# A change to a kernel

A Trainium2 kernel in raw Bass for eight cores. Each change is traced through the code before it is run; then its result is given, and at the end why.

## The inputs

From the reference program:

~~~python
kernel_name = 'mk_adaln_d1_jaxref_1024_43c8be'
def setup_inputs(seed: int = 0):
    np.random.seed(seed)
    _w = jnp.asarray
    def _L0_attn_setup():
        import jax, jax.numpy as jnp
        import numpy as np
        D_MODEL, N_HEADS, N_KV, HEAD_DIM, D_LAT = (1024, 8, 2, 128, 32)
        N_REP = N_HEADS // N_KV
        B, T = (2, 2048)
        key = jax.random.key(seed)
        ks = jax.random.split(key, 8)
        s = lambda fan_in: 1.0 / np.sqrt(fan_in)
        return {'x': jax.random.normal(ks[0], (B, T, D_MODEL), jnp.float32), 'wq': jax.random.normal(ks[1], (D_MODEL, N_HEADS * HEAD_DIM), jnp.float32) * s(D_MODEL), 'wk_down': jax.random.normal(ks[2], (D_MODEL, N_KV * D_LAT), jnp.float32) * s(D_MODEL), 'wv_down': jax.random.normal(ks[3], (D_MODEL, N_KV * D_LAT), jnp.float32) * s(D_MODEL), 'wk_up': jax.random.normal(ks[4], (D_LAT, HEAD_DIM), jnp.float32) * s(D_LAT), 'wv_up': jax.random.normal(ks[5], (D_LAT, HEAD_DIM), jnp.float32) * s(D_LAT), 'wo': jax.random.normal(ks[6], (N_HEADS * HEAD_DIM, D_MODEL), jnp.float32) * s(N_HEADS * HEAD_DIM)}
    _L0_attn_in = _L0_attn_setup()
    def _L0_ffn_setup():
        import jax, jax.numpy as jnp
        import numpy as np
        TOP_K = 2
        key = jax.random.key(seed)
        ks = jax.random.split(key, 8)
        B, T, D, H, E = (2, 2048, 1024, 512, 8)
        s = 1.0 / np.sqrt(D)
        return {'x': jax.random.normal(ks[0], (B, T, D), dtype=jnp.float32), 'W_g': jax.random.normal(ks[1], (D, E), dtype=jnp.float32) * s, 'W_gate': jax.random.normal(ks[2], (E, D, H), dtype=jnp.float32) * s, 'W_up': jax.random.normal(ks[3], (E, D, H), dtype=jnp.float32) * s, 'W_down': jax.random.normal(ks[4], (E, H, D), dtype=jnp.float32) * (1.0 / np.sqrt(H)), 'W_shared_gate': jax.random.normal(ks[5], (D, H), dtype=jnp.float32) * s, 'W_shared_up': jax.random.normal(ks[6], (D, H), dtype=jnp.float32) * s, 'W_shared_down': jax.random.normal(ks[7], (H, D), dtype=jnp.float32) * (1.0 / np.sqrt(H))}
    _L0_ffn_in = _L0_ffn_setup()
    _L0_c = _w((lambda *s: np.random.randn(*s).astype(np.float32) * 0.05)(8, 1024))
    _L0_wmod = _w((lambda *s: np.random.randn(*s).astype(np.float32) * 0.05)(1024, 6 * 1024) * (1024 ** -0.5))
    _d = {
        "L0_attn_x": _L0_attn_in["x"],
        "L0_attn_wq": _L0_attn_in["wq"],
        "L0_attn_wk_down": _L0_attn_in["wk_down"],
        "L0_attn_wv_down": _L0_attn_in["wv_down"],
        "L0_attn_wk_up": _L0_attn_in["wk_up"],
        "L0_attn_wv_up": _L0_attn_in["wv_up"],
        "L0_attn_wo": _L0_attn_in["wo"],
        "L0_ffn_W_g": _L0_ffn_in["W_g"],
        "L0_ffn_W_gate": _L0_ffn_in["W_gate"],
        "L0_ffn_W_up": _L0_ffn_in["W_up"],
        "L0_ffn_W_down": _L0_ffn_in["W_down"],
        "L0_ffn_W_shared_gate": _L0_ffn_in["W_shared_gate"],
        "L0_ffn_W_shared_up": _L0_ffn_in["W_shared_up"],
        "L0_ffn_W_shared_down": _L0_ffn_in["W_shared_down"],
        "L0_c": _L0_c,
        "L0_wmod": _L0_wmod,
    }
    _x0 = _d["L0_attn_x"]
    _d["L0_attn_x"] = jax.random.normal(jax.random.fold_in(jax.random.key(seed), 1), (8, 2048, 1024), dtype=_x0.dtype)
    del _x0
    return _d
~~~

## The kernel

This version passes the check below. Parts that the changes do not touch are left out, as marked.

~~~python
import numpy as np
import ml_dtypes
from contextlib import ExitStack
import concourse.bass as bass
import concourse.mybir as mybir
from concourse.bass_utils import run_bass_kernel_spmd
F32 = mybir.dt.float32
BF16 = mybir.dt.bfloat16
AX = mybir.AxisListType.X
ALU = mybir.AluOpType
ACT = mybir.ActivationFunctionType
T = 2048
D = 1024
NQT = T // 128
NDC = D // 128
LAT = 32
E = 8
NE = E + 1
HE = 512
# ... lines 20 to 23 left out
NXR = 8
# ... lines 25 to 31 stand in the diff
def units_to(c):
    return sum(4 * (4 * b + 4) for b in range(c))
# ... lines 34 to 37 left out
def phys(e):
    return 0 if e == E else (e + 1) % 8
def prep_rows(c):
    s = [("st", i) for i in range(4 * c, 4 * c + 4)] + [("rs", c)]
    return s + [("n1", i) for i in range(4 * c, 4 * c + 4)]
# ... lines 43 to 49 left out
    return s
# ... lines 51 to 63 stand in the diff
    for n, u in enumerate(units):
# ... lines 65 to 69 left out
def weave(main, extra):
    s, k = [], 0
    for n, x in enumerate(main):
        s.append(x)
        is_open = x[0] == "pj" and x[3] < 3
        while k < len(extra) * (n + 1) // len(main) and not (is_open and extra[k][0] in ("mr", "wo")):
            s.append(extra[k])
            k += 1
    return s + extra[k:]
def with_weights(s, w):
    return spread(s, w) if w else s
def loads(pages, experts):
    return [("w", e, k) for k in pages for e in experts if not (e == E and k >= 16)]
def attention(c):
    s = []
    for u in range(units_to(c), units_to(c + 1)):
        s.append(("u", u))
        for back in (3,):
            v = u - back
            if v >= 0 and UNITS[v][2] == 4 * UNITS[v][0] + 3:
                s.append(("nz", UNITS[v][0], UNITS[v][1]))
    return s
def merge(units, pieces):
    heads = []
    for x in units:
        if x[0] == "u":
            heads.append([x])
        else:
            heads[-1].append(x)
    s, k = [], 0
    for n, h in enumerate(heads):
        s += h
        upto = len(pieces) * (n + 1) // len(heads)
# ... lines 103 to 136 stand in the diff
    s = [("ml", 0), ("ml", 1)] + [("lx", i) for i in range(8)] + [("ml", 2)] + [("lx", i) for i in range(8, 12)]
    s += [("ml", 3)] + [("lx", i) for i in range(12, 16)] + [("ml", 4), ("ml", 5)]
    s += [("ma", 0, 0), ("wup", 0)] + [("ma", 0, k) for k in range(1, 8)]
    for dc in range(NDC + 1):
# ... lines 141 to 146 left out
    rows = [[("mr", m, 0), ("mr", m, 1)] for m in range(6)]
# ... lines 148 to 210 stand in the diff
                for k in range(1, 4):
                    at[x[:3] + (k,)] = at[x]
    return at
def build_program():
# ... lines 215 to 221 left out
    dwo = nc.dram_tensor("wo", [D, D], F32, kind="ExternalInput")
    dwg = nc.dram_tensor("w_g", [D, E], F32, kind="ExternalInput")
    dwgate = nc.dram_tensor("w_gate", [E, D, HE], F32, kind="ExternalInput")
    dwup = nc.dram_tensor("w_up", [E, D, HE], F32, kind="ExternalInput")
    dwdown = nc.dram_tensor("w_down", [E, HE, D], F32, kind="ExternalInput")
    dwsg = nc.dram_tensor("w_sg", [D, HE], F32, kind="ExternalInput")
    dwsu = nc.dram_tensor("w_su", [D, HE], F32, kind="ExternalInput")
# ... lines 229 to 231 left out
    d_h2 = nc.dram_tensor("h2_rows", [T, D], BF16, kind="Internal")
    dy = nc.dram_tensor("y", [T + 128, D], F32, kind="ExternalOutput")
# ... lines 234 to 253 left out
    with ctx:
        def sb(name, shape, dt):
            return nc.alloc_sbuf_tensor(name, shape, dt)
        def sem(name):
            return ctx.enter_context(nc.semaphore(name))
        base, _top = nc.bump_sbuf(220800)
        def at(name, shape, dt, off):
            return nc.alloc_sbuf_tensor_at(name, shape, dt, offset=base + off)
        w_k = [at("w_%d" % k, [128, 8, 512], BF16, 8192 * k) for k in range(24)]
        def low(name, shape, dt, page, off=0):
            return at(name, shape, dt, 8192 * page + off)
        def high(name, shape, dt, page, off=0):
            return at(name, shape, dt, 8192 * page + 4096 + off)
        wm = low("wm", [128, 8, 2 * D], F32, 0)
        xr = low("xr", [128, NXR, 2 * D], F32, 8)
# ... lines 269 to 272 left out
        ones32 = high("ones32", [128, 128], F32, 3, 2048)
# ... lines 274 to 280 stand in the diff
        wkv_bf = high("wkv_bf", [128, NDC, 128], BF16, 9)
# ... lines 282 to 297 left out
        rfac = high("rfac", [128, 512], F32, 13, 2048)
# ... lines 299 to 305 stand in the diff
        wg_bf = high("wg_bf", [128, NDC, 8], BF16, 23, 2560)
# ... lines 307 to 314 stand in the diff
        r_v = high("r_v", [128, NT, E], F32, 23, 1536)
# ... lines 316 to 318 left out
        gbv = at("gbv", [128, D], BF16, 196608)
        identb = at("identb", [128, 128], BF16, 198656)
# ... lines 321 to 324 left out
        idx_g = at("idx_g", [128, NR], mybir.dt.int32, 199712)
        idx_s = at("idx_s", [128, 2, NR], mybir.dt.int32, 199168)
        w_slot = at("w_slot", [128, NR], F32, 200032)
        w_addr = at("w_addr", [128, NR], mybir.dt.int32, 200192)
        xg = at("xg", [128, 2, D], BF16, 200448)
# ... lines 330 to 333 left out
        yb = at("yb", [128, 2, D], F32, 212736)
# ... lines 335 to 349 left out
        r_pad = high("r_pad", [128, NR], F32, 8, 3008)
# ... lines 351 to 358 stand in the diff
        rr = at("rr", [128, 512], F32, 210688)
        sp = [ctx.enter_context(nc.psum_tensor("sp%d" % i, [128, 2, 512], F32)) for i in range(2)]
        ps = [sp[i // 2][:, i % 2, :] for i in range(4)]
        ps += [ctx.enter_context(nc.psum_tensor("ps%d" % i, [128, 512], F32))[:, :] for i in range(4, 8)]
        psb = [p.bitcast(BF16) for p in ps]
        d_const, d_id, d_c = sem("d_const"), sem("d_id"), sem("d_c")
        d_x = [sem("d_x%d" % k) for k in range(NXR)]
        d_mod = [sem("d_mod%d" % k) for k in range(8)]
        d_wup, d_kd, d_kv = sem("d_wup"), sem("d_kd"), sem("d_kv")
        d_wq = [sem("d_wq%d" % k) for k in range(8)]
# ... lines 369 to 379 stand in the diff
        d_wm = [sem("d_w_" + m) for m in ("gate", "up", "down")]
        d_sc = [sem("d_sc%d" % k) for k in range(2)]
        p_mod, p_wup = sem("p_mod"), sem("p_wup")
        p_wqt, p_wqm, p_wo, p_tr = sem("p_wqt"), sem("p_wqm"), sem("p_wo"), sem("p_tr")
# ... lines 384 to 389 stand in the diff
        v_macc, v_mod, v_wup, v_wo = sem("v_macc"), sem("v_mod"), sem("v_wup"), sem("v_wo")
        v_st, v_hT, v_proj = sem("v_st"), sem("v_hT"), sem("v_proj")
        v_k2, v_knm, v_q2, v_kvb = sem("v_k2"), sem("v_knm"), sem("v_q2"), sem("v_kvb")
# ... lines 393 to 402 stand in the diff
        SCHED = schedule()
        XB = banks(SCHED)
# ... lines 405 to 416 left out
        with nc.Block() as block:
            @block.sync
            def _(sync):
# ... lines 420 to 430 left out
                def load_wsd(n):
# ... lines 432 to 434 left out
                    if n >= 2:
                        sync.wait_ge(g_wsd, n - 1)
                    c, dch = n // 2, n % 2
                    sync.dma_start(out=wsd_in[n % 2][:], in_=dwsd[128 * c:128 * (c + 1), 512 * dch:512 * (dch + 1)]
                                   ).then_inc(d_wsd[n % 2], 16)
# ... lines 440 to 479 stand in the diff
# ... lines 480 to 482 left out
                    elif kind == "lws":
# ... lines 484 to 498 stand in the diff
            @block.gpsimd
            def _(gpsimd):
                gpsimd.dma_start(out=wk_in[:], in_=dwkd.ap().rearrange("(p k) n -> p k n", k=8)).then_inc(d_kd, 16)
                gpsimd.dma_start(out=wv_bf[:], in_=dwvd.ap().rearrange("(p k) n -> p k n", k=8)).then_inc(d_kv, 16)
                gpsimd.dma_start(out=wg_bf[:], in_=dwg.ap().rearrange("(p k) n -> p k n", k=8)).then_inc(d_kv, 16)
# ... lines 504 to 523 left out
                def normalise1(i):
# ... lines 525 to 527 left out
# ... lines 528 to 533 stand in the diff
# ... lines 534 to 536 left out
# ... lines 537 to 561 stand in the diff
                    elif k == 15:
# ... lines 563 to 580 stand in the diff
                    if e == E:
                        done = d_ws
                    elif e == 7:
                        done = d_w7
                    gpsimd.dma_start(out=w_k[k][:, phys(e), :], in_=src).then_inc(done, 16)
                def scale_wsd(n):
# ... lines 587 to 590 left out
                    cols = slice(512 * (n % 2), 512 * (n % 2 + 1))
                    gpsimd.tensor_tensor(w_k[16 + n][:, phys(E), :], wsd_in[n % 2][:], gbv[:, cols],
                                         ALU.mult).then_inc(g_wsd, 1)
                def weight_parts():
                    gpsimd.wait_ge(v_hot, 1)
                    for q in range(4):
                        hot = r_map[q][:, :, 2, :]
                        for k in range(3):
# ... lines 599 to 625 stand in the diff
                    kind, n = item[0], item[1]
# ... lines 627 to 638 left out
                    elif kind == "s_d":
# ... lines 640 to 646 stand in the diff
                freed = {}
                def claim(b):
                    if b in freed:
                        pe.wait_ge(*freed.pop(b))
                def wup():
# ... lines 652 to 756 left out
                def scores(u):
# ... lines 758 to 764 left out
                    for hh in range(2):
                        claim(2 * (u % 2) + hh)
# ... lines 767 to 773 stand in the diff
                        for hh in range(2):
                            t = pe.matmul(sp[u % 2][:, hh, 0:128], identb[:], masked[:], start=False, stop=True,
                                          skip_group_check=True)
                    t.then_inc(p_s, 1)
# ... lines 778 to 814 left out
                def router(i):
                    pe.wait_ge(v_xr, i + 1)
# ... lines 817 to 826 stand in the diff
                    cols = r_sx[:].rearrange("p a b -> p (a b)")
# ... lines 828 to 835 left out
                def slot_map():
# ... lines 837 to 844 left out
                    t.then_inc(p_map, 1)
# ... lines 846 to 865 stand in the diff
# ... lines 866 to 868 left out
                def load_place(t):
                    k = t % 2
                    if w_place[k] is not None:
# ... lines 872 to 890 stand in the diff
                        m = expert_mm(t, ps[0][:, :], xT[t % 2][:, dc, :], dc, dc == 0, dc == NDC - 1)
# ... lines 892 to 898 stand in the diff
                        m = expert_mm(t, ps[1][:, :], xT[t % 2][:, dc, :], 8 + dc, dc == 0, dc == NDC - 1)
                    m.then_inc(p_u, 1)
                    freed[1] = (v_act, t + 1)
                def act_transpose(t):
# ... lines 903 to 908 left out
                    freed[5] = (a_aT, t + 1)
# ... lines 910 to 917 stand in the diff
                        for hc in range(4):
                            m = expert_mm(t, ps[6 + dch][:, :], actT[:, t % 2, hc, :],
                                          16 + 2 * hc + dch, hc == 0, hc == 3)
                        m.then_inc(p_dn, 1)
                        freed[6 + dch] = (v_y, 2 * t + dch + 1)
                for item in SCHED:
# ... lines 924 to 952 left out
                    elif kind == "xr":
# ... lines 954 to 959 stand in the diff
# ... lines 960 to 971 left out
            def _(vec):
# ... lines 973 to 1030 left out
                    vec.tensor_tensor(wo_pk[:, grp, cols], ps[XB[("wo", grp, dch)]], gbv[:, cols], ALU.mult).then_inc(v_wo, 1)
# ... lines 1032 to 1046 left out
                    vec.tensor_scalar(hT_at(dc, 512 * c, 512), psb[XB[("tr", c, q)]][:, 512:1024], ca_col[:, dc:dc + 1],
                                      sa_col[:, dc:dc + 1], ALU.mult, ALU.add).then_inc(v_hT, 1)
# ... lines 1049 to 1104 left out
                def normalise(i):
# ... lines 1106 to 1117 left out
                    vec.wait_ge(v_ln, i + 1)
                    vec.wait_ge(g_rstd, i + 1)
                    vec.scalar_tensor_tensor(h2o[:, i % 2, :], lnt[:], st_mv[:, i, 1:2], sab[:], ALU.mult,
                                             ALU.add).then_inc(v_h2, 1)
                def router_copy(i):
# ... lines 1123 to 1131 stand in the diff
                def per_tile(v):
                    return v[:, :, None].to_broadcast([128, NT, E])
                def top_sub():
                    vec.wait_ge(v_lg, NT)
                    vec.wait_ge(v_h2, NT)
# ... lines 1137 to 1139 left out
                def top_two():
# ... lines 1141 to 1147 left out
                    for k, sel in enumerate((r_s1, r_s2)):
# ... lines 1149 to 1153 left out
                        if k == 0:
                            then(vec.scalar_tensor_tensor(r_p[:], sel[:], -2.0, r_p[:], ALU.mult, ALU.add))
# ... lines 1156 to 1163 stand in the diff
                    then(vec.tensor_tensor(rf, wf, r_hi[:, 0, :], ALU.subtract))
# ... lines 1165 to 1203 left out
                def slot_tables():
# ... lines 1205 to 1221 left out
                    then(vec.tensor_scalar(r_ex[:, 2, :], r_ex[:, 0, :], float(E - 1), 1.0, ALU.min, ALU.add))
# ... lines 1223 to 1228 stand in the diff
                    if t:
# ... lines 1230 to 1252 stand in the diff
                vec.memset(wq_aug[1][:], 0.0).then_inc(v_init, 1)
# ... lines 1254 to 1258 left out
                for item in SCHED:
# ... lines 1260 to 1298 left out
                    elif kind == "s_d":
# ... lines 1300 to 1305 stand in the diff
                        down(n)
            @block.scalar
            def _(act):
# ... lines 1309 to 1394 left out
                def x_copy(t):
                    act.wait_ge(p_xt, t + 1)
                    if t >= 2:
                        act.wait_ge(p_u, t - 1)
                    act.copy(xT[t % 2][:].rearrange("p a b -> p (a b)"), psb[4]).then_inc(a_xt, 1)
                def act_copy(t):
                    act.wait_ge(p_at, t + 1)
# ... lines 1402 to 1413 stand in the diff
# ... lines 1414 to 1425 left out
                    elif kind == "u":
# ... lines 1427 to 1432 stand in the diff
                        hot_rows()
# ... lines 1434 to 1447 left out
    shared = {
        "wq": f32(inputs["L0_attn_wq"]),
        "wk_down": f32(inputs["L0_attn_wk_down"]),
        "wv_down": f32(inputs["L0_attn_wv_down"]),
        "wk_up": f32(inputs["L0_attn_wk_up"]),
        "wv_up": f32(inputs["L0_attn_wv_up"]),
# ... lines 1454 to 1473 left out
~~~

## The check

Each version is built for the chip and then run in the instruction-level simulator with its race detector on. The run must end, and the outputs must be finite and agree with the reference within bounds. A version can fail by a data race, a semaphore race, a deadlock, NaN or inf, wrong values, a read of memory that it has not written, or a refusal by the build. The simulator fills memory that was never written with NaN and refuses most reads of bytes that still belong to an earlier tile.

## Change 1, to the kernel above

~~~diff
--- before.py
+++ after.py
@@ -25,7 +25,7 @@
 NT = T // 128
 NR = 39
 NV = 6
-NX = 4
+NX = 6
 UNITS = [(c, p, j) for c in range(4) for p in range(4) for j in range(4 * c + 4)]
 UNO = {u: n for n, u in enumerate(UNITS)}
 NU = len(UNITS)
@@ -51,13 +51,17 @@
 def post(i):
     ahead = [("ldx", i + 2)] if i + 2 < NT else []
     return [ahead + [("out", i, 0), ("out", i, 1)], [("stat", i)], [("n", i)], [("xr", i)], [("rt", i)]]
-def post_run(tiles):
+def shared(t):
+    return [[("sg", t)], [("su", t)], [("sa", t)], [("sd", t, 0), ("sd", t, 1)]]
+def steps(posts, shares):
     s = []
-    for step in range(2 * len(tiles) + 5):
-        for n, i in enumerate(tiles):
-            k = step - 2 * n
-            if 0 <= k < 5:
-                s += post(i)[k]
+    for step in range(2 * NT + 12):
+        for i in posts:
+            if 0 <= step - 2 * i < 5:
+                s += post(i)[step - 2 * i]
+        for t in shares:
+            if 0 <= step - 2 * t - 4 < 4:
+                s += shared(t)[step - 2 * t - 4]
     return s
 def spread(units, pieces):
     s, k = [], 0
@@ -103,34 +107,21 @@
         s += pieces[k:upto]
         k = upto
     return s
-SLOT = {t: t % 4 if t < 12 else t % 2 for t in range(NT)}
-EARLIER = {t: [b for b in range(t) if SLOT[b] == SLOT[t]] for t in range(NT)}
-USES = [sum(SLOT[t] == k for t in range(NT)) for k in range(4)]
-def shared_tile(t):
-    s = [("g", t)]
+USES = [sum(t % NX == k for t in range(NT)) for k in range(NX)]
+def routed_tile(t):
+    s = []
+    if t + 2 < NR:
+        s.append(("gat", t + 2))
+    s.append(("g", t))
     if t:
         s.append(("at", t - 1))
     s.append(("u2", t))
-    if t + 1 < NT:
+    if t + 1 < NR:
         s.append(("xt", t + 1))
     if t:
         s.append(("dn", t - 1))
-    if t + 3 < NT:
-        s.append(("lh", t + 3))
-    if 2 < t + 2 < 14:
-        s.append(("ly", t + 2))
-    if t in (13, 14):
-        s.append(("ly", t + 1))
     return s
-def routed_tile(t):
-    s = []
-    if t + 2 < NT + NR:
-        s.append(("gat", t + 2))
-    s += [("g", t), ("at", t - 1), ("u2", t)]
-    if t + 1 < NT + NR:
-        s.append(("xt", t + 1))
-    s.append(("dn", t - 1))
-    return s
+HELD = 10
 LOW = (8, 0, 1, 2)
 UPP = (3, 4, 5, 6)
 def schedule():
@@ -148,63 +139,44 @@
     fold = [("wo", g, d) for g in range(2) for d in range(2)]
     s += prep_rows(0) + prep_turn(0) + weave(prep_project(0), prep_rows(1))
     f = weave(prep_turn(1) + prep_project(1), sums[2] + rows[2] + fold)
-    f = with_weights(weave(f, prep_rows(2)), [("lwo", h) for h in range(8)] + loads((15, 16, 17), UPP) + loads((16, 17), LOW))
+    f = with_weights(weave(f, prep_rows(2)), [("lwo", h) for h in range(8)] + loads((15, 16), UPP) + loads((16, 17), LOW))
     s += merge(attention(0), f)
     f = weave(prep_turn(2) + prep_project(2), sums[3] + rows[3] + sums[4] + rows[4])
     f = with_weights(weave(f, prep_rows(3)), loads((18, 19), LOW) + loads((8, 9, 10, 11), LOW))
     s += merge(attention(1), f)
     f = weave(prep_turn(3) + prep_project(3), sums[5] + rows[5])
     f = with_weights(f, loads((12, 13, 14, 15), LOW) + loads((20, 21), LOW))
-    f += [("ldx", 0), ("ldx", 1)] + with_weights(post_run(range(0, 3)), loads((22, 23), LOW) + loads((6, 14), UPP))
-    s += merge(attention(2), f)
-    f = with_weights(post_run(range(3, 12)), loads(range(8), LOW) + loads((0,), UPP))
     w = [("lws", 0), ("lws", 1)]
     for n in range(8):
         w += [("wsd", n)] + ([("lws", n + 2)] if n < 6 else [])
-    f = weave(f, w) + loads((12, 13), UPP)
+    f += [("ldx", 0), ("ldx", 1)] + with_weights(weave(steps(range(0, 3), ()), w), loads(range(8), (E,)) + loads((22, 23), LOW))
+    s += merge(attention(2), f)
+    f = with_weights(steps(range(3, 12), range(0, HELD)), loads(range(8), LOW[1:])) + loads((12, 13), UPP)
     s += merge(attention(3), f)
     s += [("pv", NU - 2), ("pv", NU - 1), ("nz", 3, 3), ("tail", 0)]
-    s += [("lh", 0), ("lh", 1), ("lh", 2), ("ly", 0), ("ly", 1), ("ly", 2)]
-    rest = {n: [] for n in range(-1, NT)}
-    for n, i in enumerate(range(12, 16)):
-        for k in range(5):
-            rest[n - 1 + (k + 1) // 2 if k else n - 1] += post(i)[k]
-    s += rest[-1]
-    s.append(("xt", 0))
-    early = loads((20, 21, 22, 4, 5), UPP)
-    late = loads((7, 9, 10, 11, 18, 19, 8, 23, 1, 2, 3), UPP)
-    for t in range(NT):
-        s += shared_tile(t)
-        s += rest[t]
-        if t == 4:
-            s += [("s_a", 0), ("s_b", 0)] + early
-        if t == 5:
-            s += [("s_c", 0), ("s_d", 0)]
-        if t == 7:
-            s.append(("s_e", 0))
-        if t == 8:
-            s.append(("s_f", 0))
-        if t >= 8:
-            s += late[:7]
-            del late[:7]
-    s += [("gat", NT), ("gat", NT + 1), ("xt", NT)]
+    s += with_weights(steps(range(12, 16), (HELD, HELD + 1)), loads((1, 2, 3), UPP))
+    s += [("s_a", 0), ("s_b", 0)] + loads((22, 11, 5), UPP)
+    rest = [sum(shared(t), []) for t in range(HELD + 2, NT)]
+    s += rest[0] + [("s_c", 0), ("s_d", 0)] + loads((0, 6, 14), UPP)
+    s += rest[1] + rest[2] + loads((18, 4, 19), UPP) + rest[3] + [("s_e", 0), ("s_f", 0)]
+    s += loads((20, 17, 21, 7, 9, 10), UPP) + [("gat", 0), ("gat", 1), ("xt", 0)] + loads((8, 23), UPP)
     last = [("w", 7, k) for k in range(24)]
-    for t in range(NT, NT + NR):
+    for t in range(NR):
         s += routed_tile(t)
-        if t > NT:
+        if t:
             s += last[:2]
             del last[:2]
-    s += [("at", NT + NR - 1), ("dn", NT + NR - 1)]
+    s += [("at", NR - 1), ("dn", NR - 1)]
     return s
 def banks(sched):
-    rings = ((0, 1, 2, 3, 4, 5, 6, 7), (6, 7), (2, 3))
+    rings = ((0, 1, 2, 3, 4, 5, 6, 7), (6, 7), (0, 1, 4, 5, 6, 7))
     phase, n, at = 0, 0, {}
     for x in sched:
         if x[0] in ("u", "tail"):
             new = 1 if x[0] == "u" else 2
             if new != phase:
                 phase, n = new, 0
-        if x[0] in ("wup", "wqt", "wqf", "mc", "mr", "wo", "tr", "kn", "qn", "out", "xr", "rt") or (x[0] == "pj" and x[3] == 0):
+        if x[0] in ("wup", "wqt", "wqf", "mc", "mr", "wo", "tr", "kn", "qn", "out", "xr", "rt", "sg", "su", "sa", "sd") or (x[0] == "pj" and x[3] == 0):
             at[x] = rings[phase][n % len(rings[phase])]
             n += 1
             if x[0] == "pj":
@@ -274,7 +246,7 @@
         wupT = high("wupT", [128, 2, 32], BF16, 3, 2560)
         k2 = high("k2", [128, 512], BF16, 3, 2688)
         wq_aug = [high("wq_aug%d" % h, [128, 4, 4, 128], BF16, 4 + h) for h in range(2)]
-        xTr = [high("xTr%d" % k, [128, NDC, 128], BF16, 4, 2048 * k) for k in range(2)]
+        xTr = [high("xTr%d" % k, [128, NDC, 128], BF16, (4, 17, 0)[k // 2], 2048 * (k % 2)) for k in range(NX)]
         h2o = high("h2o", [128, 2, D], BF16, 5)
         acc = [high("acc%d" % m, [128, D], F32, pg) for m, pg in enumerate((6, 17, 6, 14, 6, 14))]
         z_sb = [high("z_sb%d" % k, [128, T], BF16, 7 + k) for k in range(2)]
@@ -299,7 +271,7 @@
         wk_in = high("wk_in", [128, NDC, 64], BF16, 16)
         wku_s = high("wku_s", [32, 2, 128], F32, 15)
         wo_in = high("wo_in", [128, 4, 4 * D], BF16, 18)
-        xw = [high("xw%d" % k, [128, D], F32, 18 + k) for k in range(NX)]
+        xw = [high("xw%d" % k, [128, D], F32, (18, 19, 20, 21, 6, 14)[k]) for k in range(NX)]
         ca1 = high("ca1", [128, D], F32, 22)
         sab = high("sab", [128, D], BF16, 23)
         lg = high("lg", [128, NT, E], F32, 23, 2048)
@@ -307,8 +279,9 @@
         st_bn = high("st_bn", [128, 2, 2, 6], F32, 23, 2688)
         st_mv = high("st_mv", [128, NT, 2], F32, 23, 2784)
         st_l = high("st_l", [128, NQT, 4], F32, 23, 3040)
-        r_map = [high("r_map%d" % k, [128, 8, NV, NR], BF16, pg) for k, pg in enumerate((7, 9, 10, 11))]
-        r_col = [high("r_col%d" % k, [128, NT, 128], BF16, 18 + k) for k in range(2)]
+        r_map = [at("r_map%d" % k, [128, 8, NV, NR], BF16, 200448 + 3744 * k) for k in range(3)]
+        r_map.append(high("r_map3", [128, 8, NV, NR], BF16, 7))
+        r_col = [high("r_col%d" % k, [128, NT, 128], BF16, 9 + k) for k in range(2)]
         r_p = high("r_p", [128, NT, E], F32, 23)
         r_s1 = high("r_s1", [128, NT, E], F32, 23, 512)
         r_s2 = high("r_s2", [128, NT, E], F32, 23, 1024)
@@ -351,8 +324,9 @@
         r_ex = high("r_ex", [128, 3, NR], F32, 8, 3168)
         nb = at("nb", [128, 4, D], BF16, 212736)
         pT = at("pT", [128, 4, 2, 512], BF16, 200448)
-        h_rows = [xg[:, 0, :], xg[:, 1, :]] + [high("h_rows%d" % k, [128, D], BF16, 1, 2048 * (k - 2))[:, :] for k in (2, 3)]
-        y_rows = [yb[:, 0, :], yb[:, 1, :]] + [high("y_rows%d" % k, [128, D], F32, k)[:, :] for k in (2, 3)]
+        th = [at("th%d" % k, [128, HE], F32, 212736 + 2048 * k) for k in range(2)]
+        act_h = [at("act_h%d" % k, [128, HE], BF16, 216832 + 1024 * k) for k in range(2)]
+        actT_h = [at("actT_h%d" % k, [128, 4, 128], BF16, 218880 + 1024 * k) for k in range(2)]
         nln = at("nln", [8, 512], F32, 208640)
         bbf = at("bbf", [8, 512], BF16, 210688)
         rl = at("rl", [128, 512], F32, 208640)
@@ -369,11 +343,8 @@
         d_wo = [sem("d_wo%d" % k) for k in range(2)]
         d_bound = [sem("d_bound%d" % k) for k in range(2)]
         d_xw = [sem("d_xw%d" % k) for k in range(NX)]
-        d_x1 = [sem("d_x1%d" % k) for k in range(NX)]
         d_h2w = [sem("d_h2w%d" % k) for k in range(2)]
-        d_hg = [sem("d_hg%d" % k) for k in range(4)]
-        d_yl = [sem("d_yl%d" % k) for k in range(4)]
-        d_y = [sem("d_y%d" % k) for k in range(4)]
+        d_y = [sem("d_y%d" % k) for k in range(NX)]
         d_xg = [sem("d_xg%d" % k) for k in range(2)]
         d_wsd = [sem("d_wsd%d" % k) for k in range(2)]
         d_ws, d_w7 = sem("d_ws"), sem("d_w7")
@@ -384,6 +355,7 @@
         p_proj, p_nrm = sem("p_proj"), sem("p_nrm")
         p_s, p_pv, p_out = sem("p_s"), sem("p_pv"), sem("p_out")
         p_xr, p_rt, p_rank, p_map = sem("p_xr"), sem("p_rt"), sem("p_rank"), sem("p_map")
+        p_sg, p_su, p_sa, p_sd = sem("p_sg"), sem("p_su"), sem("p_sa"), sem("p_sd")
         p_xt, p_g, p_u, p_at, p_dn = sem("p_xt"), sem("p_g"), sem("p_u"), sem("p_at"), sem("p_dn")
         v_self, v_init = sem("v_self"), sem("v_init")
         p_row, v_row = sem("p_row"), sem("v_row")
@@ -393,10 +365,12 @@
         v_z, v_x1, v_xr, v_h2 = sem("v_z"), sem("v_x1"), sem("v_xr"), sem("v_h2")
         v_mv, v_ln, v_lg = sem("v_mv"), sem("v_ln"), sem("v_lg")
         v_sub, v_top, v_hot, v_tab = sem("v_sub"), sem("v_top"), sem("v_hot"), sem("v_tab")
+        v_sg, v_su, v_sd = sem("v_sg"), sem("v_su"), sem("v_sd")
         v_act, v_y = sem("v_act"), sem("v_y")
         a_c, a_n1, a_hT = sem("a_c"), sem("a_n1"), sem("a_hT")
         a_wqT, a_wq, a_proj, a_bd = sem("a_wqT"), sem("a_wq"), sem("a_proj"), sem("a_bd")
         a_exp, a_ln, a_rd, a_rexp, a_silu = sem("a_exp"), sem("a_ln"), sem("a_rd"), sem("a_rexp"), sem("a_silu")
+        a_th, a_sT = sem("a_th"), sem("a_sT")
         a_xt, a_aT, a_hot = sem("a_xt"), sem("a_aT"), sem("a_hot")
         g_rs1, g_rstd, g_n1 = sem("g_rs1"), sem("g_rstd"), sem("g_n1")
         g_wsd, g_part = sem("g_wsd"), sem("g_part")
@@ -440,40 +414,17 @@
                 def load_x(i):
                     if i == 0:
                         sync.wait_ge(p_wo, 4)
+                    elif i == 4:
+                        sync.wait_ge(p_row, 8)
                     if i >= NX:
-                        sync.wait_ge(d_x1[i % NX], 16 * (i // NX))
-                        sync.wait_ge(v_ln, i - NX + 1)
+                        sync.wait_ge(d_y[i % NX], 16 * (i // NX))
                     sync.dma_start(out=xw[i % NX][:], in_=dx[128 * i:128 * (i + 1), :]).then_inc(d_xw[i % NX], 16)
-                def store_x1(i):
-                    sync.wait_ge(v_x1, 2 * (i + 1))
-                    sync.dma_start(out=dy[128 * i:128 * (i + 1), :], in_=xw[i % NX][:]).then_inc(d_x1[i % NX], 16)
                 def store_h2(i):
                     sync.wait_ge(v_h2, i + 1)
                     sync.dma_start(out=d_h2[128 * i:128 * (i + 1), :], in_=h2o[:, i % 2, :]).then_inc(d_h2w[i % 2], 16)
-                def load_h2(t):
-                    k = SLOT[t]
-                    if EARLIER[t]:
-                        sync.wait_ge(p_xt, EARLIER[t][-1] + 1)
-                    elif k < 2:
-                        sync.wait_ge(p_pv, NU)
-                    else:
-                        sync.wait_ge(p_s, NU)
-                    sync.wait_ge(d_h2w[t % 2], 16 * (t // 2 + 1))
-                    sync.dma_start(out=h_rows[k], in_=d_h2[128 * t:128 * (t + 1), :]).then_inc(d_hg[k], 16)
-                def load_y(t):
-                    k = SLOT[t]
-                    if EARLIER[t]:
-                        sync.wait_ge(d_y[k], 16 * len(EARLIER[t]))
-                    elif k < 2:
-                        sync.wait_ge(p_tr, 16)
-                    else:
-                        sync.wait_ge(p_pv, NU)
-                    sync.wait_ge(d_x1[t % NX], 16 * (t // NX + 1))
-                    sync.dma_start(out=y_rows[k], in_=dy[128 * t:128 * (t + 1), :]).then_inc(d_yl[k], 16)
                 def store_y(t):
-                    k = SLOT[t]
-                    sync.wait_ge(v_y, 2 * (t + 1))
-                    sync.dma_start(out=dy[128 * t:128 * (t + 1), :], in_=y_rows[k]).then_inc(d_y[k], 16)
+                    sync.wait_ge(v_sd, 2 * (t + 1))
+                    sync.dma_start(out=dy[128 * t:128 * (t + 1), :], in_=xw[t % NX][:]).then_inc(d_y[t % NX], 16)
                 for item in SCHED:
                     kind, n = item[0], item[1]
                     if kind == "ml":
@@ -484,15 +435,9 @@
                         load_wsd(n)
                     elif kind == "ldx":
                         load_x(n)
-                    elif kind == "stat":
-                        store_x1(n)
                     elif kind == "n":
                         store_h2(n)
-                    elif kind == "lh":
-                        load_h2(n)
-                    elif kind == "ly":
-                        load_y(n)
-                    elif kind == "dn" and n < NT:
+                    elif kind == "sd" and item[2] == 1:
                         store_y(n)
                 for dch in range(2):
                     sync.wait_ge(d_sc[dch], 16 * NR)
@@ -528,6 +473,8 @@
                     gpsimd.wait_ge(p_tr, 4 * (i // 4))
                     gpsimd.tensor_scalar(nb[:, i % 4, :], xr[:, i % NXR, 0:D], st_l[:, i, 2:3], st_l[:, i, 3:4],
                                          ALU.mult, ALU.add).then_inc(g_n1, 1)
+                wsg_k = dwsg.ap().rearrange("(p k) n -> k p n", k=8)
+                wsu_k = dwsu.ap().rearrange("(p k) n -> k p n", k=8)
                 def weights(e, k):
                     if e in (8, 0, 1, 2):
                         if k < 8:
@@ -537,25 +484,26 @@
                         else:
                             gpsimd.wait_ge(p_proj, 6 * ((k - 16) // 2 + 1))
                     elif e == 7:
-                        gpsimd.wait_ge(p_dn, 2 * NT)
-                    elif k == 0:
-                        gpsimd.wait_ge(p_s, units_to(3))
-                    elif k == 1:
-                        gpsimd.wait_ge(p_xt, 12)
-                    elif k in (2, 3):
-                        gpsimd.wait_ge(d_y[k], 16 * USES[k])
-                    elif k in (7, 9, 10, 11, 18, 19):
-                        gpsimd.wait_ge(p_map, 1)
-                    elif k == 4:
-                        gpsimd.wait_ge(p_rt, NT)
+                        gpsimd.wait_ge(p_sd, 2 * NT)
+                    elif k in (0, 4, 17):
+                        gpsimd.wait_ge(p_su, {0: 12, 4: 14, 17: 16}[k])
+                    elif k in (1, 2):
+                        gpsimd.wait_ge(p_s, NU)
+                    elif k == 3:
+                        gpsimd.wait_ge(p_pv, NU)
                     elif k == 5:
                         gpsimd.wait_ge(p_xr, NT)
                         for b in range(2):
                             gpsimd.wait_ge(d_h2w[b], 16 * (NT // 2))
-                    elif k in (6, 14):
-                        gpsimd.wait_ge(p_row, 8)
+                    elif k in (18, 19, 20, 21, 6, 14):
+                        x = (18, 19, 20, 21, 6, 14).index(k)
+                        gpsimd.wait_ge(d_y[x], 16 * USES[x])
+                    elif k in (7, 9, 10):
+                        gpsimd.wait_ge(p_map, 1)
                     elif k in (8, 23):
                         gpsimd.wait_ge(v_tab, 1)
+                    elif k == 11:
+                        gpsimd.wait_ge(v_h2, NT)
                     elif k in (12, 13):
                         gpsimd.wait_ge(g_wsd, 8)
                         gpsimd.wait_ge(v_row, 8)
@@ -563,18 +511,13 @@
                         gpsimd.wait_ge(p_wup, 1)
                     elif k == 16:
                         gpsimd.wait_ge(v_kvb, 1)
-                    elif k == 17:
-                        gpsimd.wait_ge(p_mod, 2)
-                    elif k in (20, 21):
-                        gpsimd.wait_ge(d_x1[k - 18], 16 * (NT // NX))
-                        gpsimd.wait_ge(v_ln, NT)
                     elif k == 22:
                         gpsimd.wait_ge(v_ln, NT)
                     rows = slice(128 * (k % 8), 128 * (k % 8 + 1))
                     if k < 8:
-                        src, done = (dwsg if e == E else dwgate[e])[rows, :], d_wm[0]
+                        src, done = wsg_k[k] if e == E else dwgate[e][rows, :], d_wm[0]
                     elif k < 16:
-                        src, done = (dwsu if e == E else dwup[e])[rows, :], d_wm[1]
+                        src, done = wsu_k[k - 8] if e == E else dwup[e][rows, :], d_wm[1]
                     else:
                         hc, dch = (k - 16) // 2, k % 2
                         src, done = dwdown[e, 128 * hc:128 * (hc + 1), 512 * dch:512 * (dch + 1)], d_wm[2]
@@ -599,27 +542,26 @@
                             part = r_hi[:, k, 8 * q:8 * q + 8, None].to_broadcast([128, 8, NR])
                             gpsimd.tensor_tensor(r_map[q][:, :, 3 + k, :], hot, part, ALU.mult).then_inc(g_part, 1)
                 def gather(t):
-                    r = t - NT
-                    if r == 0:
+                    if t == 0:
                         gpsimd.wait_ge(v_tab, 1)
                         for k in range(2):
                             gpsimd.wait_ge(d_h2w[k], 16 * (NT // 2))
-                    gpsimd.wait_ge(p_xt, t - 1)
+                    elif t >= 2:
+                        gpsimd.wait_ge(p_xt, t - 1)
                     gpsimd.indirect_dma_start(xg[:, t % 2, :], None, d_h2[:, :],
-                                              bass.IndirectOffsetOnAxis(ap=idx_g[:, r:r + 1], axis=0)
+                                              bass.IndirectOffsetOnAxis(ap=idx_g[:, t:t + 1], axis=0)
                                               ).then_inc(d_xg[t % 2], 16)
                 dy_half = dy.ap().rearrange("t (h c) -> (t h) c", h=2)
                 def add_routed(t):
-                    r = t - NT
-                    if r == 0:
-                        for x in range(4):
+                    if t == 0:
+                        for x in range(NX):
                             gpsimd.wait_ge(d_y[x], 16 * USES[x])
                     for dch in range(2):
                         cols = slice(512 * dch, 512 * (dch + 1))
                         gpsimd.wait_ge(v_y, 2 * t + dch + 1)
-                        if r:
-                            gpsimd.wait_ge(d_sc[dch], 16 * r)
-                        gpsimd.indirect_dma_start(dy_half[:, :], bass.IndirectOffsetOnAxis(ap=idx_s[:, dch, r:r + 1], axis=0),
+                        if t:
+                            gpsimd.wait_ge(d_sc[dch], 16 * t)
+                        gpsimd.indirect_dma_start(dy_half[:, :], bass.IndirectOffsetOnAxis(ap=idx_s[:, dch, t:t + 1], axis=0),
                                                   yb[:, t % 2, cols], None, compute_op=ALU.add
                                                   ).then_inc(d_sc[dch], 16)
                 for item in SCHED:
@@ -640,7 +582,7 @@
                         weight_parts()
                     elif kind == "gat":
                         gather(n)
-                    elif kind == "dn" and n >= NT:
+                    elif kind == "dn":
                         add_routed(n)
             @block.tensor
             def _(pe):
@@ -767,7 +709,7 @@
                     q0 = D * p // 2 + lo % 512
                     for hh in range(2):
                         dst = sp[u % 2][:, hh, 0:w]
-                        rows = slice(64 * hh, 64 * hh + 33)
+                        rows = slice(64 * hh, 64 * hh + 64)
                         t = pe.matmul(dst, k_aug[rows, 128 * j:128 * (j + 1)], q_aug[rows, c % 2, q0:q0 + w],
                                       start=True, stop=True)
                     if j >= 4 * c:
@@ -817,10 +759,49 @@
                     b = XB[("rt", i)]
                     claim(b)
                     for dc in range(NDC):
-                        t = pe.matmul(ps[b][:, 0:8], xTr[i % 2][:, dc, :], wg_bf[:, dc, :],
+                        t = pe.matmul(ps[b][:, 0:8], xTr[i % NX][:, dc, :], wg_bf[:, dc, :],
                                       start=(dc == 0), stop=(dc == NDC - 1))
                     t.then_inc(p_rt, 1)
                     freed[b] = (v_lg, i + 1)
+                def shared_gate(t):
+                    if t == 0:
+                        pe.wait_ge(d_ws, 256)
+                    pe.wait_ge(v_xr, t + 1)
+                    b = XB[("sg", t)]
+                    claim(b)
+                    for dc in range(NDC):
+                        m = pe.matmul(ps[b], xTr[t % NX][:, dc, :], w_k[dc][:, phys(E), :], start=(dc == 0), stop=(dc == NDC - 1))
+                    m.then_inc(p_sg, 1)
+                    freed[b] = (v_sg, t + 1)
+                def shared_up(t):
+                    b = XB[("su", t)]
+                    claim(b)
+                    for dc in range(NDC):
+                        m = pe.matmul(ps[b], xTr[t % NX][:, dc, :], w_k[8 + dc][:, phys(E), :],
+                                      start=(dc == 0), stop=(dc == NDC - 1))
+                    m.then_inc(p_su, 1)
+                    freed[b] = (v_su, t + 1)
+                def shared_transpose(t):
+                    pe.wait_ge(v_su, t + 1)
+                    b = XB[("sa", t)]
+                    claim(b)
+                    for hc in range(4):
+                        m = pe.transpose(psb[b][:, 128 * hc:128 * (hc + 1)], act_h[t % 2][:, 128 * hc:128 * (hc + 1)],
+                                         identb[:])
+                    m.then_inc(p_sa, 1)
+                    freed[b] = (a_sT, t + 1)
+                def shared_down(t, dch):
+                    if dch == 0:
+                        pe.wait_ge(a_sT, t + 1)
+                    if t == 0:
+                        pe.wait_ge(g_wsd, 8)
+                    b = XB[("sd", t, dch)]
+                    claim(b)
+                    for hc in range(4):
+                        m = pe.matmul(ps[b], actT_h[t % 2][:, hc, :], w_k[16 + 2 * hc + dch][:, phys(E), :],
+                                      start=(hc == 0), stop=(hc == 3))
+                    m.then_inc(p_sd, 1)
+                    freed[b] = (v_sd, 2 * t + dch + 1)
                 def rank():
                     pe.wait_ge(v_top, 1)
                     claim(3)
@@ -846,20 +827,14 @@
                     freed[2] = (v_tab, 1)
                 w_reg, w_place, w_twice = [None, None], [None, None], [None, None]
                 def x_transpose(t):
-                    if t < NT:
-                        pe.wait_ge(d_hg[SLOT[t]], 16 * (len(EARLIER[t]) + 1))
-                        rows = h_rows[SLOT[t]]
-                    else:
-                        pe.wait_ge(d_xg[t % 2], 16 * ((t - NT) // 2 + 1))
-                        rows = xg[:, t % 2, :]
+                    pe.wait_ge(d_xg[t % 2], 16 * (t // 2 + 1))
+                    rows = xg[:, t % 2, :]
                     claim(4)
                     for dc in range(NDC):
                         m = pe.transpose(psb[4][:, 128 * dc:128 * (dc + 1)], rows[:, 128 * dc:128 * (dc + 1)], identb[:])
                     m.then_inc(p_xt, 1)
                     freed[4] = (a_xt, t + 1)
                 def expert_mm(t, dst, lhsT, k, start, stop):
-                    if t < NT:
-                        return pe.matmul(dst, lhsT, w_k[k][:, phys(E), :], start=start, stop=stop)
                     place = w_place[t % 2]
                     byte = pe.to_reg(place * 2 + (base + 8192 * k))
                     m = pe.matmul(dst, lhsT, w_k[k][:].rearrange("p a b -> p (a b)")[:, bass.ds(place, 512)],
@@ -872,19 +847,16 @@
                         pe.free_register(w_twice[k])
                         pe.free_register(w_reg[k])
                     w_reg[k] = pe.alloc_register("w_place%d" % t)
-                    pe.reg_load(w_reg[k], w_addr[0:1, t - NT:t - NT + 1])
+                    pe.reg_load(w_reg[k], w_addr[0:1, t:t + 1])
                     w_place[k] = pe.snap(w_reg[k], donate=True, min_val=0, max_val=7 * 512)
                     w_twice[k] = pe.to_reg(w_place[k] * 2)
                 def gate(t):
                     if t == 0:
-                        pe.wait_ge(d_ws, 256)
-                    if t == NT:
                         pe.wait_ge(d_wm[0], 7 * 8 * 16)
                         pe.wait_ge(v_tab, 1)
-                    if t == NT + 16:
+                    if t == 16:
                         pe.wait_ge(d_w7, 24 * 16)
-                    if t >= NT:
-                        load_place(t)
+                    load_place(t)
                     pe.wait_ge(a_xt, t + 1)
                     claim(0)
                     for dc in range(NDC):
@@ -892,7 +864,7 @@
                     m.then_inc(p_g, 1)
                     freed[0] = (a_silu, t + 1)
                 def up(t):
-                    if t == NT:
+                    if t == 0:
                         pe.wait_ge(d_wm[1], 7 * 8 * 16)
                     claim(1)
                     for dc in range(NDC):
@@ -910,8 +882,6 @@
                 def down(t):
                     pe.wait_ge(a_aT, t + 1)
                     if t == 0:
-                        pe.wait_ge(g_wsd, 8)
-                    if t == NT:
                         pe.wait_ge(d_wm[2], 7 * 8 * 16)
                     for dch in range(2):
                         claim(6 + dch)
@@ -954,6 +924,14 @@
                         router_transpose(n)
                     elif kind == "rt":
                         router(n)
+                    elif kind == "sg":
+                        shared_gate(n)
+                    elif kind == "su":
+                        shared_up(n)
+                    elif kind == "sa":
+                        shared_transpose(n)
+                    elif kind == "sd":
+                        shared_down(n, item[2])
                     elif kind == "s_c":
                         rank()
                     elif kind == "s_e":
@@ -1123,9 +1101,12 @@
                     vec.wait_ge(p_xr, i + 1)
                     if i == 0:
                         vec.wait_ge(p_proj, 24)
-                    if i >= 2:
-                        vec.wait_ge(p_rt, i - 1)
-                    vec.tensor_copy(xTr[i % 2][:].rearrange("p a b -> p (a b)"), psb[XB[("xr", i)]]).then_inc(v_xr, 1)
+                    elif i == 4:
+                        vec.wait_ge(p_s, units_to(3))
+                    if i >= NX:
+                        vec.wait_ge(p_rt, i - NX + 1)
+                        vec.wait_ge(p_su, i - NX + 1)
+                    vec.tensor_copy(xTr[i % NX][:].rearrange("p a b -> p (a b)"), psb[XB[("xr", i)]]).then_inc(v_xr, 1)
                 def logits(i):
                     vec.wait_ge(p_rt, i + 1)
                     vec.tensor_copy(lg[:, i, :], ps[XB[("rt", i)]][:, 0:8]).then_inc(v_lg, 1)
@@ -1156,8 +1137,6 @@
                     vec.tensor_tensor(r_sx[:, 1:NT + 1, :], r_s1[:], r_s2[:], ALU.add).then_inc(v_top, 1)
                 def one_hots():
                     vec.wait_ge(p_pv, NU)
-                    for x in range(2):
-                        vec.wait_ge(d_x1[x], 16 * (NT // NX))
                     tiles, first, last = r_cnt[:, 0, :], r_cnt[:, 1, :], r_cnt[:, 2, :]
                     wf, rf = r_w[:].rearrange("p a b -> p (a b)"), r_res[:].rearrange("p a b -> p (a b)")
                     then(vec.tensor_copy(r_hi[:, 0, :], wf))
@@ -1223,6 +1202,24 @@
                     then(vec.scalar_tensor_tensor(r_ex[:, 0, :], r_ex[:, 2, :], 512.0, r_ex[:, 1, :],
                                                   ALU.mult, ALU.add))
                     vec.tensor_copy(w_addr[:], r_ex[:, 0, :]).then_inc(v_tab, 1)
+                def shared_silu(t):
+                    k = t % 2
+                    vec.wait_ge(a_th, t + 1)
+                    vec.scalar_tensor_tensor(th[k][:], th[k][:], 1.0, ps[XB[("sg", t)]], ALU.add,
+                                             ALU.mult).then_inc(v_sg, 1)
+                def shared_gated(t):
+                    k = t % 2
+                    vec.wait_ge(v_sg, t + 1)
+                    vec.wait_ge(p_su, t + 1)
+                    if t >= 2:
+                        vec.wait_ge(p_sa, t - 1)
+                    vec.scalar_tensor_tensor(act_h[k][:], th[k][:], 0.5, ps[XB[("su", t)]], ALU.mult,
+                                             ALU.mult).then_inc(v_su, 1)
+                def shared_add(t, dch):
+                    cols = slice(512 * dch, 512 * (dch + 1))
+                    vec.wait_ge(p_sd, 2 * t + dch + 1)
+                    vec.tensor_tensor(xw[t % NX][:, cols], xw[t % NX][:, cols], ps[XB[("sd", t, dch)]],
+                                      ALU.add).then_inc(v_sd, 1)
                 def gated(t):
                     vec.wait_ge(a_silu, t + 1)
                     vec.wait_ge(p_u, t + 1)
@@ -1230,23 +1227,15 @@
                         vec.wait_ge(p_at, t)
                     vec.tensor_tensor(act_s[:], ps[1][:, :], silu_s[:], ALU.mult).then_inc(v_act, 1)
                 def down(t):
-                    r = t - NT
-                    if r < 0:
-                        vec.wait_ge(d_yl[SLOT[t]], 16 * (len(EARLIER[t]) + 1))
-                    elif r < 2:
+                    if t == 0:
                         vec.wait_ge(v_tab, 1)
-                        vec.wait_ge(d_y[r], 16 * USES[r])
                     for dch in range(2):
                         cols = slice(512 * dch, 512 * (dch + 1))
-                        if r > 1:
-                            vec.wait_ge(d_sc[dch], 16 * (r - 1))
+                        if t > 1:
+                            vec.wait_ge(d_sc[dch], 16 * (t - 1))
                         vec.wait_ge(p_dn, 2 * t + dch + 1)
-                        if t < NT:
-                            row = y_rows[SLOT[t]][:, cols]
-                            vec.tensor_tensor(row, row, ps[6 + dch][:, :], ALU.add).then_inc(v_y, 1)
-                        else:
-                            vec.scalar_tensor_tensor(yb[:, t % 2, cols], ps[6 + dch][:, :], w_slot[:, r:r + 1],
-                                                     gbv[:, cols], ALU.mult, ALU.mult).then_inc(v_y, 1)
+                        vec.scalar_tensor_tensor(yb[:, t % 2, cols], ps[6 + dch][:, :], w_slot[:, t:t + 1],
+                                                 gbv[:, cols], ALU.mult, ALU.mult).then_inc(v_y, 1)
                 vec.memset(ones32[:], 1.0)
                 vec.memset(onesb[:], 1.0)
                 vec.memset(wq_aug[0][:], 0.0)
@@ -1300,6 +1289,12 @@
                         one_hots()
                     elif kind == "s_f":
                         slot_tables()
+                    elif kind == "sg":
+                        shared_silu(n)
+                    elif kind == "su":
+                        shared_gated(n)
+                    elif kind == "sd":
+                        shared_add(n, item[2])
                     elif kind == "u2":
                         gated(n)
                     elif kind == "dn":
@@ -1402,12 +1397,20 @@
                     if t >= 2:
                         act.wait_ge(p_dn, 2 * (t - 1))
                     act.copy(actT[:, t % 2, :, :].rearrange("p a b -> p (a b)"), psb[5][:, 0:512]).then_inc(a_aT, 1)
+                def shared_tanh(t):
+                    act.wait_ge(p_sg, t + 1)
+                    if t >= 2:
+                        act.wait_ge(v_su, t - 1)
+                    act.activation(th[t % 2][:], ps[XB[("sg", t)]], ACT.Tanh, scale=0.5).then_inc(a_th, 1)
+                def shared_copy(t):
+                    act.wait_ge(p_sa, t + 1)
+                    if t >= 2:
+                        act.wait_ge(p_sd, 2 * (t - 1))
+                    act.copy(actT_h[t % 2][:].rearrange("p a b -> p (a b)"), psb[XB[("sa", t)]][:, 0:512]).then_inc(a_sT, 1)
                 def gate(t):
                     act.wait_ge(p_g, t + 1)
                     if t:
                         act.wait_ge(v_act, t)
-                    else:
-                        act.wait_ge(v_z, 16)
                     act.activation(silu_s[:], ps[0][:, :], ACT.Silu).then_inc(a_silu, 1)
                 for item in SCHED:
                     kind, n = item[0], item[1]
@@ -1427,6 +1430,10 @@
                         exponent(n)
                     elif kind == "nz":
                         factors(n, item[2])
+                    elif kind == "sg":
+                        shared_tanh(n)
+                    elif kind == "sa":
+                        shared_copy(n)
                     elif kind == "s_b":
                         top_exp()
                     elif kind == "s_d":
~~~

### Trace

1. The hunks in order.
   - `NX` goes 4 to 6. `post_run` becomes `steps`, with `shared(t)` items sg, su, sa, sd.
   - `SLOT`/`EARLIER` go; `USES` counts `t % NX`. `routed_tile` runs t = 0..38. `HELD = 10`.
   - `schedule` moves the weight loads; phase-2 ring is (0,1,4,5,6,7), and the sg/su/sa/sd banks come from the rings.
   - `xTr` gets six buffers (pages 4, 17, 0 high) and `xw` six (18..21, 6, 14). `r_map` moves to 200448 plus page 7, `r_col` to pages 9 and 10. `th`, `act_h`, `actT_h` sit at 212736..220924.
   - Sync: x1 store and h2/y loads removed; `store_y` follows `v_sd`.
   - Gpsimd: new wait table in `weights`, shared weights read as `(p k) n -> k p n`, gather and scatter reindexed.
   - PE: `scores` rows 33 to 64, shared functions added, `t < NT` branches removed.
   - Vector: `router_copy` waits, shared functions, `down` simplified. Scalar: `shared_tanh`, `shared_copy`; the `v_z` wait removed.

2. Shared weight order. `xTr` is the moving/stationary operand beside `wg_bf`, which loads by `"(p k) n -> p k n", k=8`, so chunk dc holds rows 8p+dc. `wsg_k[k]` gives rows 8p+k on partition p. Old `xT` used 128·dc+p with `dwsg[rows]`. The router pairs `xTr[:, dc, :]` with `wg_bf[:, dc, :]`, so the new order agrees with it. Content also matches if `xTr` holds h2; the router's transpose source lies in omitted lines, but logits are taken from it. One question is whether the router input is the modulated row h2 or the row before modulation. Logits with raw `wg_bf` must be of h2, as the reference router takes h2. Consistent.

3. Shared weight loads. `loads(range(8),(E,))` with k<8, and k 8..15 for E come from LOW loads of pages 8..15 (LOW holds 8). Pages 16 up for E come from `scale_wsd`. `d_ws` counts 16·16 = 256: pages 0..7 and 8..15, once each. `loads(range(8), LOW[1:])` omits E, so no duplicate. Closed.

4. UPP pages must each load once for experts 3..6: (15,16), (12,13), (1,2,3), (22,11,5), (0,6,14), (18,4,19), (20,17,21,7,9,10), (8,23). Set: 0,1,2,3,4,5,6,7,8,9,10,11,12,13,14,15,16,17,18,19,20,21,22,23. All 24. LOW for 0,1,2: 16,17; 18,19; 8..11; 12..15; 20,21; 22,23; 0..7. All 24. `d_wm[0]` reaches 7·8·16 from experts 0..6. Closed.

5. `xTr` overlays. `xTr[2]`, `[3]` lie at page 17 high, shared with `acc[1]` (D F32 = 4096 bytes, page 17). The `acc[1]` row is consumed early by mc 1, far before post; the copy waits `p_proj` ≥ 24 at i = 0 and PE order puts mc before. `xTr[4]`, `[5]` lie at page 0 high. Who else used page 0 high? Old code waited `p_s ≥ units_to(3)` before loading page 0, and the new i == 4 copy waits the same. Post for tiles 3..11 runs in attention(3), so i = 4 comes after. PE places units_to(3) scores before these items: no cycle. Closed.

6. `xw[4]`, `xw[5]` on 6 and 14 carry acc[0],[2],[4] and acc[3],[5]; load i = 4 waits `p_row ≥ 8`, the same count the old load of 6 and 14 used. Load i = 5 follows on the same sync queue. `ldx 4` is issued with post(2) in merge(attention(2)); `p_row` reaches 8 by rows[5], before the post items on PE. Closed.

7. x-ring reuse. `load_x(6)` waits `d_y[0] ≥ 16`, from `store_y(0)`, queued in sync at ("sd",0,1). Position of `ldx 6`: post(4)[0] at step 8 in `steps(range(3,12), range(0,10))`, earliest step of post(3) being 6. sd(0) has step − 4 = 3, step 7. So store 0 at step 7 precedes ldx 6 at step 8 in sync order. Generally ldx i+2 at step 2i, sd(i−4) at step 2(i−4)+7 = 2i−1. Closed. In the third call `steps(range(12,16),(10,11))`: ldx 14 at step 24 needs store 8: step 23, in the second call. ldx 15 at step 26 needs store 9, step 25, in the second call, which runs to 2·16+11. Closed. There is no ldx beyond 15.

8. Does ldx 6 overwrite bytes something still reads? `d_y[0]` follows v_sd(0), after x1, stats and ln of tile 0 on vector; the `lnt` source is read on vector or scalar. Normalise 0 is `v_ln` in vector order, issued before sd(0) (post step 4 of i = 0). An activation read by another engine would feed `v_ln`. Closed.

9. `xTr` reuse: copy i = 6 waits `p_rt ≥ 1` and `p_su ≥ 1`. xr(6) is at step 15; su(0) at step 5. Generally xr(i) at 2i+3, su(i−6) at 2i−7. No cycle on PE. `shared_gate(t)` waits `v_xr ≥ t+1`: sg at 2t+4, xr at 2t+3. Gate 0 at step 4 needs xr(0), done in the previous call. Order holds. Sharing for t = 12..15 after the third call, xTr of 12..15 in slots 0..3 and 10, 11 in 4, 5. Closed.

10. UPP waits: page 17 waits `p_su ≥ 16`, placed after rest[3]; page 0 (xTr 4,5) waits `p_su ≥ 12`, last user tile 11. Yes. Page 4 (xTr 0,1: tiles 12, 13) waits 14. Yes. The high halves: expert 3 has phys 4, byte 4096 up. Pages 18..21, 6, 14 wait `d_y[x] ≥ 16·USES[x]`: USES = 3,3,3,3,2,2. Page 18 loads waits tile 12 store: queued at rest[0]. Page 6 waits d_y[4] = tiles 4, 10; page 14 = 5, 11. Page 19 waits tile 13: rest[1]. Pages 20, 21 wait tiles 14, 15: after rest[3]. No gpsimd cycle: sync waits `v_sd`, vector waits PE.

11. Gpsimd cycle check around s_d (`weight_parts`, waits v_hot, then `p_map`). Loads (18,4,19) come between s_c/s_d and s_e; they need nothing later. Page 7, 9, 10 wait `p_map` after s_e. Closed. Page 11 waits `v_h2 ≥ NT`; `xw`-free pages 1,2 wait `p_s`, 3 waits `p_pv` = NU, queued before. Page 22 `v_ln`. Closed.

12. `r_map[0..2]` at 200448+11232 = 211680 size: 8·6·39·2 = 3744 bytes, so end 211680. They overlay pT (200448..208640), nln/rl (208640), bbf/rr (210688..212736). rr and rl are read by the nz(3,3) factors on vector/scalar, whose writes into z are queued before on vector. `act.wait_ge(v_z,16)` removed only guarded `silu_s`. `a_hot` rows written by scalar `hot_rows`, after vector's v_hot chain presumably. xg begins at 200448: gather 0 writes it; it waits `v_tab`, following p_map. Closed. r_col on 9, 10 high: z_sb/wkv_bf predecessors at page 9 done by `p_pv`/`p_out`; z_sb are pages 7, 8. r_map3 on page 7 = z_sb[0], read by out matmuls of tile 15, before PE s_c. Vector orders x1 15 after p_out. Closed.

13. `th` at 212736 (to 216832), `act_h` to 218880, `actT_h` to 220928 > 220800? Each actT_h is 4·128·2 = 1024: 218880+2048 = 220928. yb: 212736+2·1024·4 = 220928 also, and nb 4·2048 = 8192, same end. So existing tensors already end there. Overlay on nb: read by tr transposes, `p_tr` 16; first sg 0 is after pj(3), in attention(3), and tanh waits `p_sg`, which PE issues after all tr. Closed. yb writes at t = 0 wait only `v_tab` and p_dn; `act_h` last reader PE sa 15, `actT_h` sd 15, PE order before p_dn. Closed.

14. `th` reuse: tanh t waits `v_su ≥ t−1`. In `shared_silu` ps bank is read by both scalar and vector; vector waits `a_th`, ordered. `freed[b]=(v_sg)` fires after. Tanh·0.5 form: (tanh+1)·g·0.5·u is silu·u. Correct. `shared_gated` waits `v_sg` itself. `shared_add` reads xw after x1 by vector's wait on `v_x1`; store after ≥ 2(t+1). The two dch halves are disjoint.

15. Bank rings: in phase 1 ring is (6,7). sg(t) in 6, su in 7, sa, sd alternating with post items; each claim is `freed.pop`. The `sg` bank is freed at v_sg, needing scalar tanh and vector; queue order for vector follows SCHED. Is there a cycle, with PE waiting on a claim set by a later item? Freed values are by earlier items. Vector at su waits p_su, earlier. Closed. In phase 2, banks 0,1,4,5,6,7; 2, 3 are for rank and slot map; sp banks 0/1 hold scores u−1, claimed through freed from the units. Bank 4 and 5 pv accumulators: claimed likewise, in lines omitted. At handover from phase 2, `claim(0)` etc. pop the releases of the last shared items. Ring bank 4 to `x_transpose(0)` claim(4). Good.

16. `scores` rows 64·hh..64·hh+64 instead of 33. K becomes 64, and reads rows 33..63 and 97..127 of `k_aug` and `q_aug`. Who writes these? `wq_aug` is memset to 0.0 fully, with [4][4][128] columns, so q's projection could yield 128 rows with zeros. k_aug rows beyond 32: the filling lines are left out. If `k_aug` is not written there, NaN or an unwritten read follows. `q_aug` rows come from a projection with padded `wq_aug`, M = 128, and a copy of all 128 is plausible; `wkv_bf` has 128 columns. The deciding lines for `k_aug` are left out.

17. Routed tiles: `gat` 0, 1 then xt 0 waits `d_xg[0] ≥ 16`; t = 2 waits `p_xt ≥ 1`. x_copy t≥2 waits p_u t−1. scatter t=0 waits all d_y. `down` t = 2 waits `d_sc ≥ 16`. Last weights wait `p_sd ≥ 32`; `t == 16` waits d_w7: 24 loads at 2 per tile from t = 1 are issued by t = 12. Place 7 is phys(7) = 0, the E slot; its last reader is sd 15. Closed. `s_a` still waits v_lg 16.

18. The strongest exposure is the k_aug/q_aug rows in step 16, which hangs on unseen lines; zero-padded weights make it plausible. The other overlays closed: the riskiest, `xTr[4]` on page 0 high, is covered by `vec.wait_ge(p_s, units_to(3))`. The forecast is a pass with the widened read as the remaining doubt.

Verdict before the run: it passes the check (chance of passing: 66 in 100).

### Result

The version passed the check. It also gave the right result on a Trainium2 chip.

## Why change 1 passed

A near version deadlocked:

~~~text
DeadlockException: Deadlock detected!
simulate(): machine quiescent with 5 timeline(s) still parked — deadlock:
  Core 0: PE waits for DVE, DVE waits for PE.
  Core 0: PE is stuck at I-3396 (EventSemaphore, just before kernel.py:801): v_sg (Sem209) is 1 and must be >= 2. DVE I-9271 (TensorScalarPtr, kernel.py:1208) would add 1, but comes 3 instructions after I-9268, where DVE is stuck; 14 more instructions would add to it.
  Core 0: DVE is stuck at I-9268 (EventSemaphore, just before kernel.py:1219): p_sd (Sem177) is 1 and must be >= 2. PE I-3400 (Matmult, kernel.py:801) would add 1, but comes 4 instructions after I-3396, where PE is stuck; 30 more instructions would add to it.
[cut]
~~~

From that version to this one:

~~~diff
--- before.py
+++ after.py
@@ -1203,9 +1203,11 @@
                                                   ALU.mult, ALU.add))
                     vec.tensor_copy(w_addr[:], r_ex[:, 0, :]).then_inc(v_tab, 1)
-                def shared_gated(t):
+                def shared_silu(t):
                     k = t % 2
                     vec.wait_ge(a_th, t + 1)
                     vec.scalar_tensor_tensor(th[k][:], th[k][:], 1.0, ps[XB[("sg", t)]], ALU.add,
                                              ALU.mult).then_inc(v_sg, 1)
+                def shared_gated(t):
+                    k = t % 2
                     vec.wait_ge(v_sg, t + 1)
                     vec.wait_ge(p_su, t + 1)
@@ -1288,4 +1290,6 @@
                     elif kind == "s_f":
                         slot_tables()
+                    elif kind == "sg":
+                        shared_silu(n)
                     elif kind == "su":
                         shared_gated(n)
~~~

The riskiest spot is the two-bank ring `(6, 7)` that the shared-expert items draw from during attention(3). Steps 6 and 7 of `steps(range(3, 12), range(0, HELD))` draw in the order out(3,0), out(3,1), sa(0), sg(1), sd(0,0), sd(0,1), su(1). Two draws apart means the same bank, so sd(0,1) reuses the bank of sg(1). Before its matmuls, PE must claim `freed[b] = (v_sg, t + 1)`, which is `v_sg` at 2.

DVE runs its instructions in order. In the near version, the instruction that raises `v_sg` sat in `shared_gated`, run at su(1), which comes after sd(0,1). DVE therefore stopped first in `shared_add(0, 1)`, needing `p_sd` at 2. The message shows this: PE is stuck with `v_sg` at 1, DVE with `p_sd` at 1, and I-9271 lies 3 instructions after I-9268.

This version dispatches `shared_silu(n)` at `elif kind == "sg":`, so DVE releases the bank of sg(1) before it reaches sd(0,1). The rule comes from the code and the message: the increment that releases a bank must be queued ahead of any wait that depends on the bank's next user. The other shared releases, `v_su`, `a_sT` and `v_sd`, already sit at their own items.

The trace in hindsight. The forecast was right. Step 15 decided it, with "Freed values are by earlier items", but it did not trace which item increments `v_sg` or follow sg(1) to sd(0,1), the pair that the message reports.

Step 15 is false in "sg(t) in 6, su in 7". From sg(0) the draws are su(0), out(3,0), out(3,1), sa(0), sg(1): five, so sg(1) takes the other bank.

Two slips changed nothing. Step 1 ends the new tensors at 220924, where step 13 rightly computes 220928. Step 8 puts normalise at "post step 4", but `post(i)` lists `("n", i)` third and `("rt", i)` fifth; both still come before sd(0).

Step 16's doubt about rows 33 to 63 and 97 to 127 of `k_aug` and `q_aug` rested on left-out lines. The pass settles it in the simulator and the right result on the chip settles it there. Steps 2, 8 and 12 also leaned on left-out lines (router source, stats readers, `silu_s` placement).

To carry over. When new work shares a small PSUM bank ring, list the draws in order and check that the instruction releasing each bank is queued on its engine before any wait that depends on that bank's next user.
